# A change to a kernel

A Trainium2 kernel in raw Bass. Each change is traced through the code before it is run; then its result is given, and at the end why.

## The inputs

From the reference program:

~~~python
kernel_name = 'mk_gnn_ffn_d2_gnn_r8_45d8c4'
~~~

The reference program's inputs, by name, type and shape:

~~~text
x: float32 [6250, 256]
src: int32 [100000]
dst: int32 [100000]
edge_type_8: int32 [100000]
L0_gnn_W: float32 [8, 256, 256]
L0_gnn_attn_src: float32 [8, 32]
L0_gnn_attn_dst: float32 [8, 32]
L0_ffn_router_w: float32 [32, 256]
L0_ffn_router_b: float32 [32]
L0_ffn_W1: float32 [32, 256, 64]
L0_ffn_b1: float32 [32, 64]
L0_ffn_W2: float32 [32, 64, 256]
L0_ffn_b2: float32 [32, 256]
L1_gnn_weight: float32 [256, 256]
L1_gnn_attn_l: float32 [4, 64]
L1_gnn_attn_r: float32 [4, 64]
L1_ffn_Wr: float32 [256, 8]
L1_ffn_br: float32 [8]
L1_ffn_ln_g: float32 [8, 256]
L1_ffn_ln_b: float32 [8, 256]
L1_ffn_W1: float32 [8, 256, 1024]
L1_ffn_b1: float32 [8, 1024]
L1_ffn_W2: float32 [8, 1024, 256]
L1_ffn_b2: float32 [8, 256]
~~~

## The kernel

This version passes the check below. Parts that the changes do not touch are left out, as marked.

~~~python
import concourse.bass as bass
from concourse import mybir
from contextlib import ExitStack
F32 = mybir.dt.float32
I32 = mybir.dt.int32
F16 = mybir.dt.float16
BF16 = mybir.dt.bfloat16
ALU = mybir.AluOpType
ACT = mybir.ActivationFunctionType
AX = mybir.AxisListType
P = 128
N = 6250
# ... lines 13 to 27 left out
SG = 4
STEPS0 = -(-GROUPS0 // SG)
ST = SG * G
WK = P // H0
WS0 = WK // SG
WIN0 = -(-STEPS0 // WS0)
# ... lines 34 to 43 left out
assert BITS ** SG <= 1 << 24 and NT <= BITS
assert STEPS % RING == 0 and WS0 == 4 and GROUPS0 <= STEPS0 * SG <= GT and GC * P >= GT
# ... lines 46 to 122 left out
class Norm:
# ... lines 124 to 159 left out
    def transpose(self, pe, t, u):
        self.xn_ok.done(pe, t)
        self.t_ok.slot(pe, t)
        for c in range(DC):
            last = self.nc.tensor.transpose(self.banks[u][:, c * P:(c + 1) * P], self.xn[:, u, c * P:(c + 1) * P], self.k.ident[:, :])
# ... lines 165 to 204 left out
def relation_rows(nc, a, k):
    with Stage(nc, "rows") as s:
        bank = s.banks()
# ... lines 208 to 224 left out
        blk, blk_row, packed = s.sb("block_of_group", [P, GC]), s.sb("block_row", [1, GC * P]), s.sb("packed", [1, GT // SG])
# ... lines 226 to 395 left out
        def _(v):
# ... lines 397 to 402 left out
            ch.link(nc.vector.tensor_scalar(k.ident[:, :], k.iota[:, :], k.col[:, 0:1], None, ALU.is_equal))
# ... lines 404 to 442 left out
            def block_lines():
# ... lines 444 to 447 left out
                for j in range(3):
                    ch.link(nc.vector.tensor_scalar(diag[:, j, :], k.ident[0:NT, 0:NT], bl[:, j:j + 1], None, ALU.mult))
# ... lines 450 to 506 left out
            def turn5():
                v.wait_ge(block_in, 16)
                word = blk_row[:, 0:GT].rearrange("o (m j) -> o m j", j=SG)
                ch.link(nc.vector.scalar_tensor_tensor(packed[:, :], word[:, :, SG - 1], float(BITS), word[:, :, SG - 2], ALU.mult, ALU.add))
                for j in reversed(range(SG - 2)):
# ... lines 512 to 544 left out
        def _(pe):
            pe.wait_ge(consts, 1)
            for r in range(R):
# ... lines 548 to 551 left out
                for fc in range(DC):
                    for oc in range(DC):
                        last = nc.tensor.transpose(bank[2 + r % 4][:, fc * D + oc * P:fc * D + (oc + 1) * P],
                                                   wn[:, r, oc, fc * P:(fc + 1) * P], k.ident[:, :])
# ... lines 556 to 583 left out
            for t in range(NT):
# ... lines 585 to 593 left out
                if t == 27:
                    pe.wait_ge(first_ok, 1)
                    pe.wait_ge(turn_free, 3 * G)
                    for j in range(2):
                        last = nc.tensor.transpose(bank[7][:, j * P:j * P + NT], ends_nf[:, j, :], k.ident[0:NT, 0:NT])
                    last.then_inc(first_ps, 1)
                if TURN0 <= t < TURN0 + 3 * G:
# ... lines 601 to 604 left out
                    for c in range(GC):
                        last = nc.tensor.transpose(bank[7][:, c * P:(c + 1) * P], turned[:, n, c, j * P:(j + 1) * P], k.ident[:, :])
                    last.then_inc(turn_ps, 1)
def attend0(nc, a, k):
    with Stage(nc, "sum") as s:
        bank = s.banks()
        pick_b, side_b, w_b, sum_b = bank[0:2], bank[2], bank[3], bank[4:8]
        DVE, PE = mybir.EngineType.DVE, mybir.EngineType.PE
# ... lines 613 to 622 left out
        S = H0 * K18 + 2
# ... lines 624 to 637 left out
        hot_ok, msg_ok, summed, added = (s.sem(n) for n in ("one_hot_ready", "messages_ready", "summed", "added"))
# ... lines 639 to 646 left out
        def _(pool):
            nc.gpsimd.memset(zero[:, :], 0.0).then_inc(zero_ok, 1)
            for n in range(STEPS0):
                if n >= RING:
                    pool.wait_ge(summed, (n - RING + 1) * SG)
# ... lines 652 to 655 left out
        def _(sp):
            def near_load(n):
                sp.dma_start(near[:, n % 2, :], k.local_tab[n * SG:(n + 1) * SG, :].rearrange("(o g) e -> o (g e)", o=1).broadcast_to([P, ST * P])).then_inc(near_in[n % 2], 16)
# ... lines 659 to 667 left out
            for n in range(STEPS0 - 2):
# ... lines 669 to 676 left out
        def _(act):
# ... lines 678 to 686 left out
            def one_hot(m):
# ... lines 688 to 693 left out
                if m >= 2:
                    act.wait_ge(summed, (m - 1) * SG)
                nc.scalar.activation(flat(hot[:, m % 2, :, :]), off[:, :], ACT.Relu, scale=-1.0, bias=k.ones[:, 0:1]).then_inc(hot_ok, 1)
            def window(w):
# ... lines 698 to 702 left out
                nc.scalar.activation(ring[:, w % 2 * WS0 * ST:(w % 2 + 1) * WS0 * ST, D:W0], w_b[:, 0:GE].rearrange("p (t h) -> p t h", h=H0), ACT.Copy).then_inc(w_ok, 1)
            turn(0)
            turn(1)
            for n in range(STEPS0 + LAG):
                if n + 2 < STEPS0:
                    turn(n + 2)
                if 0 <= n - LAG + 1 < STEPS0:
# ... lines 710 to 713 left out
        def _(v):
# ... lines 715 to 732 left out
            def add_src(n):
                v.wait_ge(gathered[n % RING], (n // RING + 1) * ST * 16)
                v.wait_ge(part_ok, n + 1)
                o, z = n % WS0 * SG, n % RING * ST
                nc.vector.tensor_tensor(score[:, n // WS0 % 2, :, o:o + SG, :], part[:, :, :].rearrange("p (g j) h -> p j g h", j=G),
                                        ring[:, z:z + ST, D:W0].rearrange("p (g j) h -> p j g h", j=G), ALU.add).then_inc(scored, 1)
            def messages(m, half):
# ... lines 740 to 743 left out
                by = w_b[:, o:o + ST // 2 * H0].rearrange("p (t h o) -> p t h o", t=ST // 2, o=1).broadcast_to([P, ST // 2, H0, HD0])
                nc.vector.tensor_tensor(to, to, by, ALU.mult).then_inc(msg_ok, 1)
            def add(g, b):
                v.wait_ge(summed, g + 1)
                if g:
                    v.wait_ge(added, g)
                nc.vector.tensor_tensor(col(k.acc, b), sum_b[g % SG][:, 0:W0], col(k.acc, b), ALU.add).then_inc(added, 1)
# ... lines 751 to 781 left out
            def carry_columns(w):
                v.wait_ge(carry_ps, w + 1)
                nc.vector.tensor_copy(carry_c[:, :], side_b[:, 2 * P:2 * P + 2]).then_inc(carry_c_ok, 1)
            def under_max(w):
                v.wait_ge(carry_c_ok, w + 1)
                for j in range(2):
                    nc.vector.scalar_tensor_tensor(seg[:, :], mask[:, w % 2, 1 + j, 0:GE], carry_c[:, j:j + 1], seg[:, :], ALU.mult, ALU.max).then_inc(max_ok, 1)
                    v.wait_ge(max_ok, w * 2 + j + 1)
                nc.vector.tensor_tensor(diff[:, :], raw[:, :], seg[:, :], ALU.subtract).then_inc(diff_ok, 1)
            def less_one(w):
                v.wait_ge(fade_ok, w + 1)
                nc.vector.tensor_scalar(fade[:, :], fade[:, :], -1.0, None, ALU.add).then_inc(less_ok, 1)
            def rescale(w, b):
                v.wait_ge(gain_ps, w + 1)
                if w:
                    v.wait_ge(added, w * WK)
                nc.vector.tensor_scalar(gain[:, :], side_b[:, GAIN:GAIN + H0], 1.0, None, ALU.add).then_inc(gain_ok, 1)
                v.wait_ge(gain_ok, w + 1)
                to = col(k.acc, b)
                nc.vector.tensor_tensor(to[:, D:W0], to[:, D:W0], gain[:, :], ALU.mult)
                rows_ = to[:, 0:D].rearrange("p (h d) -> p h d", h=H0)
                nc.vector.tensor_tensor(rows_, rows_, gain[:, :].rearrange("p (h o) -> p h o", o=1).broadcast_to([P, H0, HD0]), ALU.mult).then_inc(faded, 1)
                v.wait_ge(faded, w + 1)
            new = None
            for n in range(STEPS0 + LAG + 1):
                m, w = n - LAG, n // WS0 - 1
                scoring, adding, late = n < STEPS0, 0 <= m < STEPS0, 0 < m <= STEPS0
                turning, fading = n % WS0 == 0 and 0 <= w < WIN0, n % WS0 == 1 and 0 <= w < WIN0
                old = new
                new = unpacked(nc, DVE, k.blocks[0:1, m:m + 1], BITS, SG, NT - 1) if adding else None
                if scoring:
                    relation(n)
                if fading:
                    less_one(w)
                if turning:
                    leaky(w)
                if turning:
                    max_forward(w)
                if late:
                    add(m * SG - 2, old[2])
                if turning:
                    max_backward(w)
                if scoring:
                    keep(n)
                if late:
                    add(m * SG - 1, old[3])
                if adding:
                    messages(m, 0)
                if turning:
                    row_ends(w)
                if scoring:
                    reduce(n)
                if turning:
                    link(w)
                    carry_over(w)
                if adding:
                    messages(m, 1)
                if turning:
                    new_top(w)
                if fading:
                    rescale(w, new[0])
                if adding:
                    add(m * SG, new[0])
                if turning:
                    carry_columns(w)
                if scoring:
                    add_src(n)
                if turning:
                    under_max(w)
                if adding:
                    add(m * SG + 1, new[1])
        @block.tensor
        def _(pe):
            def pick(n):
                b = unpacked(nc, PE, k.blocks[0:1, n:n + 1], BITS, SG, NT - 1)
                pe.wait_ge(turned, n + 1)
                if n >= 2:
                    pe.wait_ge(kept_ok, n - 1)
                for u in range(ST):
                    last = nc.tensor.matmul(pick_b[n % 2][:, u * R * H0:(u + 1) * R * H0], hotT[:, n % 2, u, :], col(k.dst_half, b[u // G]), start=True, stop=True)
                last.then_inc(picked, 1)
            def total(m, j):
                g = m * SG + j
                pe.wait_ge(hot_ok, m + 1)
                pe.wait_ge(msg_ok, m * 2 + j // 2 + 1)
                if g >= SG:
                    pe.wait_ge(added, g - SG + 1)
                for u in range(G):
# ... lines 870 to 875 stand in the diff
                    last = nc.tensor.transpose(side_b[:, j * P:(j + 1) * P], score[:, w % 2, j, :, :].rearrange("p g h -> p (g h)"), k.ident[:, :])
                last.then_inc(score_ps, 1)
            def turn_ends(w):
                pe.wait_ge(seg_ok, w * 2 + 2)
                nc.tensor.transpose(side_b[0:1, 0:P], seg[:, GE - 1:GE], k.ident[:, :])
                nc.tensor.transpose(side_b[0:1, P:2 * P], seg[:, 0:1], k.ident[:, :]).then_inc(ends_ps, 1)
            def turn_carry(w):
                pe.wait_ge(carry_ok, w + 1)
                for j in range(2):
                    last = nc.tensor.transpose(side_b[:, 2 * P + j:2 * P + j + 1], carry[:, j, :, :].rearrange("o c h -> o (c h)"), k.ident[0:1, 0:1])
                last.then_inc(carry_ps, 1)
            def turn_weights(w):
                pe.wait_ge(exp_ok, w + 1)
                for j in range(G):
                    last = nc.tensor.transpose(w_b[:, 0:GE].rearrange("p (g j h) -> p j g h", j=G, h=H0)[:, j], ex[:, j * P:(j + 1) * P], k.ident[:, :])
                last.then_inc(w_ps, 1)
            def spread_fade(w, m):
                pe.wait_ge(less_ok, w + 1)
                pe.wait_ge(hot_ok, m + 1)
                nc.tensor.matmul(side_b[:, GAIN:GAIN + H0], hot[0:1, m % 2, 0, :], fade[0:1, :], start=True, stop=True).then_inc(gain_ps, 1)
            pick(0)
            for n in range(STEPS0 + LAG):
                m, w = n - LAG, n // WS0 - 1
                adding = 0 <= m < STEPS0
# ... lines 900 to 907 stand in the diff
                    turn_ends(w)
# ... lines 909 to 919 stand in the diff
    word = registers(nc, eng, ap, bits ** n - 1)[0]
    width = bits.bit_length() - 1
    return [((word >> (width * j)) & (bits - 1)).with_bounds(min_val=0, max_val=top) for j in range(n)]
def route_tiles(experts, top, step=P):
    return (N * top + experts * (step - 1)) // step
class Route:
    def __init__(self, nc, s, k, experts, top, spare=0, step=P):
        self.nc, self.k, self.K, self.top = nc, k, experts, top
        self.step, self.shift = step, step.bit_length() - 1
        self.tiles = route_tiles(experts, top, step) + spare
        self.place = [s.sb(f"place{j}", [P, NT]) for j in range(top)]
        self.expert = s.sb("expert", [1, self.tiles], I32)
    def work_in(self, s, bank):
        experts, top, self.bank = self.K, self.top, bank
        K, T = experts, self.tiles
        self.logits = s.sb("logits", [P, NT, K])
        self.pick = [s.sb(f"pick{j}", [P, NT, K]) for j in range(top)]
        self.best = [s.sb(f"best{j}", [P, NT]) for j in range(top)]
        self.at = s.sb("at", [P, NT])
        self.work = s.sb("work", [P, NT, K])
        self.mask = self.logits
        self.reset = self.work[:, :, :].rearrange("p t e -> p (t e)").rearrange("p (e t) -> p e t", e=K)
        self.number, self.total = s.sb("number", [P, K]), s.sb("total", [P, K, NT])
        self.running = s.sb("running", [P, K, NT])
        self.count, self.start_row, self.count_i = s.sb("count", [P, K]), s.sb("start_row", [P, K]), s.sb("count_i", [P, K], I32)
        self.valid = s.sb("valid", [P, 1])
        self.tile_row_i, self.tile_row = s.sb("tile_row_i", [1, T], I32), s.sb("tile_row", [1, T])
        self.tile_cmp, self.expert_f = s.sb("tile_cmp", [1, T, K]), s.sb("expert_f", [1, T])
        self.iotas, self.picked, self.counted = s.sem("route_iotas"), s.sem("picked"), s.sem("counted")
        self.per = NT * K // 4 if NT * K > 512 else NT * K
        self.chunks = NT * K // self.per
        assert self.per <= 512 and self.chunks * self.per == NT * K
    def pool(self):
        nc = self.nc
        nc.gpsimd.iota(self.tile_row_i[:, :], [[self.step, self.tiles]], base=0, channel_multiplier=0).then_inc(self.iotas, 1)
    def choose(self, v, ch, t0=0, t1=NT):
        nc, K, n = self.nc, self.K, t1 - t0
        b3 = lambda x: x.rearrange("p (t o) -> p t o", o=1).broadcast_to([P, n, K])
        bk = lambda x: x.rearrange("p (o e) -> p o e", o=1).broadcast_to([P, n, K])
        logits, work, at = self.logits[:, t0:t1, :], self.work[:, t0:t1, :], self.at[:, t0:t1]
        if t0 == 0:
            ch.link(nc.vector.tensor_copy(self.number[:, :], self.k.iota[:, 0:K]))
        for j in range(self.top):
            best, pick = self.best[j][:, t0:t1], self.pick[j][:, t0:t1, :]
            ch.link(nc.vector.reduce_max(best, logits, AX.X))
            ch.link(nc.vector.tensor_tensor(work, logits, b3(best), ALU.is_equal))
            ch.link(nc.vector.scalar_tensor_tensor(work, work, -1000.0, bk(self.number[:, :]), ALU.mult, ALU.add))
            ch.link(nc.vector.tensor_reduce(at, work, AX.X, ALU.min))
            ch.link(nc.vector.scalar_tensor_tensor(pick, bk(self.number[:, :]), -1000.0, b3(at), ALU.add, ALU.is_equal))
            if j + 1 < self.top:
                ch.link(nc.vector.scalar_tensor_tensor(logits, pick, -3e38, logits, ALU.mult, ALU.add))
    def vector(self, v, ch):
        nc, K = self.nc, self.K
        v.wait_ge(self.iotas, 1)
        ch.link(nc.vector.tensor_scalar(self.valid[:, :], self.k.col[:, :], float(TAIL), None, ALU.is_lt))
        ch.link(nc.vector.tensor_copy(self.mask[:, :, :], self.pick[0][:, :, :]))
        for j in range(1, self.top):
            ch.link(nc.vector.tensor_tensor(self.mask[:, :, :], self.mask[:, :, :], self.pick[j][:, :, :], ALU.add))
        ch.link(nc.vector.tensor_scalar(self.mask[:, NT - 1, :], self.mask[:, NT - 1, :], self.valid[:, 0:1], None, ALU.mult))
        v.sem_inc(self.picked, 1)
        ch.link(nc.vector.tensor_copy(self.tile_row[:, :], self.tile_row_i[:, :]))
        v.wait_ge(self.counted, 1)
        w = flat(self.work[:, :, :])
        for n in range(self.chunks):
            ch.link(nc.vector.tensor_copy(w[:, n * self.per:(n + 1) * self.per], self.bank[4 + n][:, 0:self.per]))
        ch.link(nc.vector.tensor_copy(self.total[:, :, :], self.work[:, :, :].rearrange("p t e -> p e t")))
        ch.link(nc.vector.memset(self.reset, 1.0))
        ch.link(nc.vector.memset(self.reset[:, :, 0:1], 0.0))
        ch.link(nc.vector.tensor_tensor_scan(flat(self.running[:, :, :]), flat(self.reset), flat(self.total[:, :, :]), 0.0, ALU.mult, ALU.add))
        ch.link(nc.vector.tensor_scalar(self.count[:, :], self.running[:, :, NT - 1], float(self.step - 1), None, ALU.add))
        ch.link(nc.vector.tensor_copy(self.count_i[:, :], self.count[:, :]))
        ch.link(nc.vector.tensor_scalar(self.count_i[:, :], self.count_i[:, :], self.shift, self.shift, ALU.arith_shift_right, ALU.logical_shift_left))
        ch.link(nc.vector.tensor_copy(self.count[:, :], self.count_i[:, :]))
        ch.link(nc.vector.tensor_tensor_scan(self.start_row[:, :], self.count[:, :], self.count[:, :], 0.0, ALU.add, ALU.bypass))
        ch.link(nc.vector.tensor_tensor(self.start_row[:, :], self.start_row[:, :], self.count[:, :], ALU.subtract))
        ch.link(nc.vector.tensor_tensor(self.running[:, :, :], self.running[:, :, :], self.total[:, :, :], ALU.subtract))
        sr = self.start_row[:, :].rearrange("p (e o) -> p e o", o=1).broadcast_to([P, K, NT])
        ch.link(nc.vector.tensor_tensor(self.running[:, :, :], self.running[:, :, :], sr, ALU.add))
        ch.link(nc.vector.tensor_copy(self.work[:, :, :], self.running[:, :, :].rearrange("p e t -> p t e")))
        for n in range(self.chunks):
            c = w[:, n * self.per:(n + 1) * self.per]
            ch.link(nc.vector.tensor_tensor(c, self.bank[n][:, 0:self.per], c, ALU.add))
        for j in range(self.top):
            ch.link(nc.vector.tensor_tensor(self.mask[:, :, :], self.pick[j][:, :, :], self.work[:, :, :], ALU.mult))
# ... lines 1004 to 1067 left out
def moe0(nc, a, k):
    with Stage(nc, "moe0") as s:
        bank = s.banks()
# ... lines 1071 to 1084 left out
        spare = flat(route.pick[0][:, :, :])[:, 0:4 * D].rearrange("p (u f) -> p u f", u=4)
# ... lines 1086 to 1267 left out
        def _(pe):
            pe.wait_ge(router, 32)
            for c in range(DC):
                last = nc.tensor.transpose(bank[4][:, c * E0:(c + 1) * E0], rw_n[:, c * P:(c + 1) * P], k.ident[0:E0, 0:E0])
            last.then_inc(rw_ps, 1)
            pe.wait_ge(rw_ok, 1)
            def rows_turned(t):
# ... lines 1275 to 1277 left out
                for c in range(DC):
                    last = nc.tensor.transpose(bank[t % 2][:, c * P:(c + 1) * P], xn[:, t % XN, c * P:(c + 1) * P], k.ident[:, :])
# ... lines 1280 to 1301 left out
            def turn(i, slot):
                u = slot % 4
                pe.wait_ge(tile_in[slot], (i + 1) * 16)
                for c in range(DC):
                    last = nc.tensor.transpose(bank[2 * u + 1][:, D + c * P:D + (c + 1) * P], taken(slot)[:, c * P:(c + 1) * P], k.ident[:, :])
                last.then_inc(x_ps.sem, 1)
            def four(n, i, half):
# ... lines 1309 to 1318 left out
                for u in range(4):
                    h_ok.done(pe, n + u)
                    nc.tensor.transpose(bank[2 * u][:, 3 * P:4 * P], hid[:, u, :], k.ident[:, :]).then_inc(ht_ps.sem, 1)
# ... lines 1322 to 1364 left out
def attend1(nc, a, k):
    with Stage(nc, "gnn1") as s:
        bank = s.banks()
# ... lines 1368 to 1680 left out
        def _(pe):
            pe.wait_ge(loaded, 16 * (1 + 2 * H1))
            for oc in range(DC):
                for fc in range(DC):
                    last = nc.tensor.transpose(bank[4][:, oc * D + fc * P:oc * D + (fc + 1) * P], w[:, fc, oc * P:(oc + 1) * P], k.ident[:, :])
# ... lines 1686 to 1693 left out
            def turn(t):
# ... lines 1695 to 1697 left out
                for c in range(DC):
                    last = nc.tensor.transpose(bank[t % 2][:, c * P:(c + 1) * P], xn[:, t % 2, c * P:(c + 1) * P], k.ident[:, :])
# ... lines 1700 to 1713 left out
            def turn1(t):
# ... lines 1715 to 1717 left out
                for c in range(DC):
                    last = nc.tensor.transpose(bank[t % 2][:, c * P:(c + 1) * P], xn1[:, t % RING2, c * P:(c + 1) * P], k.ident[:, :])
# ... lines 1720 to 1742 left out
def experts1(nc, a, k):
    with Stage(nc, "moe1") as s:
        bank = s.banks()
        Q = MC // 2
        route, DVE, PE, SC = k.route1, mybir.EngineType.DVE, mybir.EngineType.PE, mybir.EngineType.Activation
# ... lines 1748 to 1900 left out
        def _(pe):
            pe.wait_ge(small, 64)
            for j in range(2):
                for c in range(DC):
                    o = (j * DC + c) * E1
                    nc.tensor.transpose(bank[7][:, o:o + E1], rows8[:, j, c * P:(c + 1) * P], k.ident[0:E1, 0:E1])
            nc.tensor.transpose(bank[7][:, 4 * E1:4 * E1 + E1 * MC], rowsb[:, :], k.ident[0:E1 * MC, 0:E1 * MC]).then_inc(small_ps, 1)
# ... lines 1908 to 1911 left out
            def turn(i, u):
                pe.wait_ge(tile_in[u], (i + 1) * 32)
                xe_ok.slot(pe, i * 2 + u)
                for c in range(DC):
                    for h in range(2):
                        o = c * B1 + h * P
                        last = nc.tensor.transpose(bank[4 + u][:, o:o + P], xi[:, u, h, c * P:(c + 1) * P], k.ident[:, :])
# ... lines 1919 to 1952 left out
def build(nc, a):
# ... lines 1954 to 1968 left out
    with Stage(nc, "all") as s:
        k.iota, k.ident, k.before, k.ones = (s.sb(n, [P, P]) for n in ("iota", "ident", "before", "ones"))
        k.col = s.sb("col", [P, 1])
        k.route1 = Route(nc, s, k, E1, 2, SPARE, B1)
        with Stage(nc, "nodes") as n:
# ... lines 1974 to 1977 left out
            with Stage(nc, "gnn0") as g:
# ... lines 1979 to 1981 left out
                k.blocks = g.sb("blocks", [1, GT // SG], I32)
# ... lines 1983 to 2011 left out
~~~

## The check

Each version is built for the chip and then run in the instruction-level simulator with its race detector on. The run must end, and the outputs must be finite and agree with the reference within bounds. A version can fail by a data race, a semaphore race, a deadlock, NaN or inf, wrong values, a read of memory that it has not written, or a refusal by the build. The simulator fills memory that was never written with NaN and refuses most reads of bytes that still belong to an earlier tile.

## Change 1, to the kernel above

~~~diff
--- before.py
+++ after.py
@@ -870,6 +870,9 @@
                     t = j * G + u
                     last = nc.tensor.matmul(sum_b[j][:, 0:W0], hot[:, m % 2, t, :], ring[:, m % RING * ST + t, :], start=(u == 0), stop=(u == G - 1))
                 last.then_inc(summed, 1)
+            def unread():
+                for u in range(6):
+                    nc.tensor.matmul(w_b[:, 384:384 + P], k.ident[:, :], k.ident[:, :], start=True, stop=True)
             def turn_scores(w):
                 pe.wait_ge(scored, min((w + 1) * WS0, STEPS0))
                 for j in range(G):
@@ -900,8 +903,6 @@
                 turning, fading = n % WS0 == 0 and 0 <= w < WIN0, n % WS0 == 1 and 0 <= w < WIN0
                 if turning:
                     turn_scores(w)
-                if n + 1 < STEPS0:
-                    pick(n + 1)
                 if fading:
                     spread_fade(w, m)
                 if turning:
@@ -909,11 +910,14 @@
                 if adding:
                     total(m, 0)
                     total(m, 1)
+                if n + 1 < STEPS0:
+                    pick(n + 1)
                 if turning:
                     turn_carry(w)
                 if adding:
                     total(m, 2)
                     total(m, 3)
+                    unread()
                 if turning:
                     turn_weights(w)
 def unpacked(nc, eng, ap, bits, n, top):
~~~

### Trace

1. Hunks.
- Hunk 1 adds `unread()`: six matmuls, `k.ident` by `k.ident`, into `w_b[:, 384:384 + P]` (`bank[3]`), with no wait and no increment.
- Hunk 2 removes `pick(n + 1)` from between `turn_scores(w)` and `spread_fade(w, m)`. It touches `pick_b`, `turned`, `kept_ok`, `picked`.
- Hunk 3 reinserts `pick(n + 1)` after `total(m, 1)` and calls `unread()` after `total(m, 3)`.

2. Operands of `unread()`. `k.ident` is a [128, 128] SBUF tile allocated in stage "all". The vector engine writes it in `relation_rows`, before this stage's transposes use it. The output goes to PSUM, which is the legal target for TensorE. With fp32 columns, 384..511 are bytes 1536..2047, inside one 2 KiB bank. The dtype of `s.banks()` is left out. No refusal follows from the printed lines.

3. Do the columns overlap live data? `turn_weights` writes `w_b[:, 0:GE]`. `less_one` uses `side_b`-fed data, and `under_max` uses `mask[..., 0:GE]` with `seg`. `side_b[:, 2 * P:2 * P + 2]` follows score columns `j * P` for j < G, which suggests G = 2 and GE = 256, but both values are left out. At GE = 256 the columns 0..255 and 384..511 are disjoint.

4. Written-bits. `start=True` clears the bits of all of bank 3, not the data. The other writers of `w_b` are the transposes in `turn_weights`, and no printed matmul accumulates into `w_b`. The weights keep their values.

5. Is bank 3 read by another engine while `unread()` writes it? There are two readers:
- `messages(m, half)` on the vector engine: `by = w_b[:, o:o + ST // 2 * H0]`, then `.then_inc(msg_ok, 1)`.
- `window(w)` on the scalar engine: reads `w_b[:, 0:GE]`, then `.then_inc(w_ok, 1)`.

The Trainium skill, "PSUM — Partial Sum Buffer", states that two engines on one bank and quadrant collide even at disjoint columns. It says the guard must be by bank × quadrant, not by address. All accesses here span 128 partitions, so each one needs ordering.

6. Reads before `unread()` of step m. `total(m, 3)` waits `msg_ok >= m * 2 + 3 // 2 + 1 = 2m + 2`.
- m = 0 needs 2, m = 5 needs 12, and the last step needs 2·STEPS0.
- That count means `messages(m, 0)` and `messages(m, 1)` have completed.
- `unread()` is issued behind that wait, so these reads precede it.
- `window` fills `ring[..., D:W0]`, which `total` reads, so it must already complete before the totals of its window. Its linking wait is left out.

7. Reads after `unread()` of step m. The matmuls carry no `then_inc`. The last increment before them is `summed` = 4m + 4, attached to the last matmul of `total(m, 3)`. The vector program in the next trip (m' = m + 1) runs:
- `add(4m' - 2)`, waiting `summed >= 4m + 3`.
- `add(4m' - 1)`, waiting `summed >= 4m + 4`.
- `messages(m + 1, 0)`, reading `w_b`.

For m = 0, `summed` reaches 4 when `total(0, 3)` completes, while six fp32 matmuls of 128 columns still follow. The vector engine performs one add, then reads bank 3.

8. Does another wait cover the gap? `keep(n)` sits between them, and presumably consumes `picked`; its body is left out. In PE trip n the order is now `total(m, 1)`, `pick(n + 1)`, `total(m, 2)`, `total(m, 3)`, `unread()`. So `picked` for vector trip n + 1 is incremented before `unread()`, as it also was at the old position. It cannot cover the writes.

The waits at the head of `messages` are left out. They passed with the old PE stream, where the only later bank-3 write is `turn_weights`, with `w_ps`. That runs only when `n % WS0 == 0`. After such a trip, a `w_ps` or `w_ok` wait can order the next read behind `unread()`, since the Trainium skill, "TensorE: Matmul & The Clock Gate", states that matmuls complete in program order. On the other three trips of each four, the next PE increments (`summed`, `picked`) come in trip n + 1. They sit behind `total(m + 1, 0)`, which waits `msg_ok >= 2m + 3`, the very read in question. `spread_fade` yields `gain_ps`, awaited only later in `rescale`. Nothing can order `messages(m + 1, 0)` after `unread()`.

9. The moved `pick`. PE trip n now runs `total(m, 0)` and `total(m, 1)` first.
- They wait `hot_ok >= m + 1`, `msg_ok >= 2m + 1` and `added >= g - 3`, that is 4m − 3 and 4m − 2. The vector engine supplies these in trip n − 1 and early in trip n, needing only `pick(n)` from PE trip n − 1.
- `pick(n + 1)` waits `kept_ok >= n`, met by `keep(n - 1)`.
- It also waits `turned >= n + 2`, from the scalar `turn(n + 1)`, issued in scalar trip n − 1 ahead of `one_hot`.

No cycle appears among the printed waits.

10. Weighing. The operands are legal, the values survive and the reordered `pick` closes. The remaining fault is TensorE writing bank 3 with no semaphore path to the vector read in `messages(m + 1, 0)`. It recurs on most trips, from the first adding steps. The bytes are probably disjoint, so a pass is possible if the timed overlap is missed. The forecast is a PSUM bank conflict.

Verdict before the run: it fails with a data race (chance of passing: 27 in 100).

### Result

The version failed with a data race.

~~~text
PsumBankConflict: PSUM bank conflict (core 0): DVE READ(sum_bank3) and the earlier PE WRITE(sum_bank3) both use PSUM bank 3, partitions 0-31, and nothing orders them: the earlier instruction is PE instruction #1151 and engine DVE is only synchronized with PE instructions through #1145.
Prior Instruction I-17669 :  PE Matmult out=[dt.float32@sum_bank3_set+384:[[512, 128], [1, 128]]] in=[dt.float32@all_ident_set:[[128, 128], [1, 128]], dt.float32@all_ident_set:[[128, 128], [1, 128]]] start_tensor_calc=True stop_tensor_calc=True tile_size=(128, 128) tile_position=(0, 0) 
Current Instruction I-8920 : DVE TensorTensor wait:S[sum_weights_ready]>=1 out=[dt.float32@sum_ring_set+2112:[[16896, 128], [264, 4], [1, 256]]] in=[dt.float32@sum_ring_set+2112:[[16896, 128], [264, 4], [1, 256]], dt.float32@sum_bank3_set+64:[[512, 128], [1, 32], [0, 32]]] op=AluOpType.mult  update:S[sum_messages_ready]++1
~~~

## Trying a fix

Steps 7 and 8 found it: PE #1151 is the sixth matmul of `unread()` at m = 0, #1145 the end of `total(0, 3)`, and `sum_bank3_set+64` the read of `messages(1, 0)`. An increment already awaited must follow the six; `total(m, 3)` supplies it.

~~~diff
--- before.py
+++ after.py
@@ -917,6 +917,6 @@
                 if adding:
                     total(m, 2)
+                    unread()
                     total(m, 3)
-                    unread()
                 if turning:
                     turn_weights(w)
~~~

`total(m, 2)` already waits `msg_ok >= 2m + 2`, so both reads of step m precede `unread()`. `add(4m + 3)` waits `summed >= 4m + 4` before `messages(m + 1, 0)`, and that increment now follows the six matmuls. `window` likely waits `w_ps`, and its read is covered backwards through `sum_weights_ready`. No count changes. The remaining risk is the moved `pick`, where a left-out wait could have leaned on its old place. Chance of passing: 91 in 100.

The patched version passed the check.

The pass confirms that `total(m, 3)`'s last increment, now behind the six matmuls, orders them before `messages(m + 1, 0)`; the patched version was not run on a chip. It is a cure: all six matmuls, their bank and the moved `pick` stay. It gives up signalling the fourth sum before the filler, so `add(4m + 3)` also waits for it. That `window` waits `w_ps` was a guess at left-out lines.

## Why change 1 failed

The rule is that two engines on one PSUM bank and quadrant must be ordered by semaphore, whatever the columns; it stands in the message and in the Trainium skill, "PSUM — Partial Sum Buffer". Before the change the only printed writer of `w_b` was `turn_weights`, likely covered through `w_ps`, `window` and `sum_weights_ready`. On a chip an overlap in time would raise `PSUM_COLLISION` and mostly give the read wrong data, by that page (not run).

The trace in hindsight. Steps 7 and 8 decided it.
- Step 8, increments "sit behind `total(m + 1, 0)`": on turning trips `score_ps` and `ends_ps` come earlier, and `score_ps` likely orders that read. So step 10's "most trips" is likely two of four.
- Step 9, "needing only `pick(n)`": `add(m * SG - 1)` also needs `summed >= 4m`. Step 9 also has the vector engine supply `hot_ok`; the scalar `one_hot` increments it.
- Step 10, "if the timed overlap is missed": the message judges semaphore order, not timing.

Steps 3, 6 and 8 rested on left-out lines. The message settles fp32, ST = 8, and the wait `sum_weights_ready >= 1` in `messages`.

To carry over. When matmuls are added that write a PSUM bank, even in unused columns, list every read or write of that bank by another engine in the same quadrants. Check that semaphores order each one before or after the added matmuls; one that comes after needs, for example, a wait that covers an increment on the last added matmul, on a later one, or on a drain behind them.
